# Rebalancing late weight splitting and the expert loop: unit counts, fill schedule, engine order, split result copy

A Trainium2 kernel in raw Bass, reviewed for correctness before it was run.

## The reference

~~~python
import numpy as np
import jax
import jax.numpy as jnp
def _softmax(x, axis=-1):
    return jax.nn.softmax(x, axis=axis)
def _gelu(x):
    return jax.nn.gelu(x, approximate=True)
def _silu(x):
    return jax.nn.silu(x)
def _sigmoid(x):
    return jax.nn.sigmoid(x)
def _layernorm(x, axis=-1, eps=1e-05):
    m = jnp.mean(x, axis=axis, keepdims=True)
    v = jnp.var(x, axis=axis, keepdims=True)
    return (x - m) / jnp.sqrt(v + eps)
def _scatter_add(tgt, idx, src, axis=0):
    return tgt.at[idx].add(src)
def _segment_sum(src, seg, n):
    return jax.ops.segment_sum(src, seg, n)
kernel_name = 'mk_xattn_ffn_d1_seqx_r4_db7af0'
def setup_inputs(seed: int=0):
    np.random.seed(seed)
    _w = jnp.asarray
    def _rec_inputs():
        import jax
        import jax.numpy as jnp
        _rk = jax.random.key(seed)
        x = -0.0005207 + 1.001 * jax.random.normal(jax.random.fold_in(_rk, 1), (8, 256, 256), jnp.float32)
        _lenS = 256 - jax.random.randint(jax.random.fold_in(_rk, 7), (8,), 0, max(1, 256 // 4) + 1, jnp.int32)
        _lenS2 = 77 - jax.random.randint(jax.random.fold_in(_rk, 8), (8,), 0, max(1, 77 // 4) + 1, jnp.int32)
        _ctx_1024P = jax.random.normal(jax.random.fold_in(_rk, 11), (8, 16, 256), jnp.float32)
        _ctx_1024c = jax.random.dirichlet(jax.random.fold_in(_rk, 511), 0.3 * jnp.ones((16,), jnp.float32), (8, 77))
        _ctx_1024t = jnp.einsum('bsk,bkd->bsd', _ctx_1024c, _ctx_1024P)
        _ctx_1024t = _ctx_1024t * jax.lax.rsqrt(jnp.mean(jnp.square(_ctx_1024t)) + 1e-12) * 0.953939
        ctx_1024 = -1.39393e-06 + 0.999914 * (_ctx_1024t + 0.3 * jax.random.normal(jax.random.fold_in(_rk, 611), (8, 77, 256), jnp.float32))
        itok_BxS_0_1023 = jax.random.randint(jax.random.fold_in(_rk, 12), (8, 256), 0, 256, jnp.int32)
        itok_BxS2_0_2047 = jax.random.randint(jax.random.fold_in(_rk, 13), (8, 77), 0, 512, jnp.int32)
        return (x, ctx_1024, itok_BxS_0_1023, itok_BxS2_0_2047)
    x, ctx_1024, itok_BxS_0_1023, itok_BxS2_0_2047 = _rec_inputs()
    def _L0_xattn_setup():
        import jax, jax.numpy as jnp
        import numpy as np
        DIM = 256
        H = 16
        HD = DIM // H
        SCALE = HD ** (-0.5)
        LAMBDA_INIT = 0.1
        EPS = 1e-06
        def _split_heads(x, B, N):
            return x.reshape(B, N, H, HD).transpose(0, 2, 1, 3)
        key0 = jax.random.key(seed)
        ks = jax.random.split(key0, 12)
        B, Nq, Nk = (2, 256, 512)
        w = 0.02
        inp = {'query': jax.random.normal(ks[0], (B, Nq, DIM), jnp.float32), 'key': jax.random.normal(ks[1], (B, Nk, DIM), jnp.float32), 'value': jax.random.normal(ks[2], (B, Nk, DIM), jnp.float32), 'qpos': jax.random.randint(ks[3], (B, Nq), 0, Nq, jnp.int32), 'kpos': jax.random.randint(ks[4], (B, Nk), 0, Nk, jnp.int32), 'q1_w': jax.random.normal(ks[5], (DIM, DIM), jnp.float32) * w, 'q2_w': jax.random.normal(ks[6], (DIM, DIM), jnp.float32) * w, 'kv1_w': jax.random.normal(ks[7], (2 * DIM, DIM), jnp.float32) * w, 'kv2_w': jax.random.normal(ks[8], (2 * DIM, DIM), jnp.float32) * w, 'proj_w': jax.random.normal(ks[9], (DIM, DIM), jnp.float32) * w, 'proj_b': jnp.zeros((DIM,), jnp.float32), 'norm_w': jnp.ones((DIM,), jnp.float32), 'lambda_1': jnp.ones((1, H, 1, 1), jnp.float32), 'lambda_2': jnp.full((1, H, 1, 1), 1.0 - LAMBDA_INIT * (1.0 / 12.0), jnp.float32)}
        return inp
    _L0_xattn_all = _L0_xattn_setup()
    _L0_xattn_in = {k: v for k, v in _L0_xattn_all.items() if k in ('q1_w', 'q2_w', 'kv1_w', 'kv2_w', 'proj_w', 'proj_b', 'norm_w', 'lambda_1', 'lambda_2')}
    del _L0_xattn_all
    def _L0_ffn_setup():
        import jax, jax.numpy as jnp
        import numpy as np
        TOP_K = 2
        key = jax.random.key(seed)
        k1, k2, k3, k4 = jax.random.split(key, 4)
        B, S, H, I, E = (2, 512, 256, 1024, 8)
        return {'hidden_states': jax.random.normal(k1, (B, S, H), jnp.float32), 'gate_w': jax.random.normal(k2, (E, H), jnp.float32) * 0.02, 'gate_up_proj': jax.random.normal(k3, (E, 2 * I, H), jnp.float32) * 0.02, 'down_proj': jax.random.normal(k4, (E, H, I), jnp.float32) * 0.02}
    _L0_ffn_all = _L0_ffn_setup()
    _L0_ffn_in = {k: v for k, v in _L0_ffn_all.items() if k in ('gate_w', 'gate_up_proj', 'down_proj')}
    del _L0_ffn_all
    return {'x': x, 'ctx_1024': ctx_1024, 'itok_BxS_0_1023': itok_BxS_0_1023, 'itok_BxS2_0_2047': itok_BxS2_0_2047, 'L0_xattn_q1_w': _L0_xattn_in['q1_w'], 'L0_xattn_q2_w': _L0_xattn_in['q2_w'], 'L0_xattn_kv1_w': _L0_xattn_in['kv1_w'], 'L0_xattn_kv2_w': _L0_xattn_in['kv2_w'], 'L0_xattn_proj_w': _L0_xattn_in['proj_w'], 'L0_xattn_proj_b': _L0_xattn_in['proj_b'], 'L0_xattn_norm_w': _L0_xattn_in['norm_w'], 'L0_xattn_lambda_1': _L0_xattn_in['lambda_1'], 'L0_xattn_lambda_2': _L0_xattn_in['lambda_2'], 'L0_ffn_gate_w': _L0_ffn_in['gate_w'], 'L0_ffn_gate_up_proj': _L0_ffn_in['gate_up_proj'], 'L0_ffn_down_proj': _L0_ffn_in['down_proj']}
def reference(x, ctx_1024, itok_BxS_0_1023, itok_BxS2_0_2047, L0_xattn_q1_w, L0_xattn_q2_w, L0_xattn_kv1_w, L0_xattn_kv2_w, L0_xattn_proj_w, L0_xattn_proj_b, L0_xattn_norm_w, L0_xattn_lambda_1, L0_xattn_lambda_2, L0_ffn_gate_w, L0_ffn_gate_up_proj, L0_ffn_down_proj):
    import jax
    import jax.numpy as jnp
    def _L0_xattn_ref(query, key, value, qpos, kpos, q1_w, q2_w, kv1_w, kv2_w, proj_w, proj_b, norm_w, lambda_1, lambda_2):
        import jax, jax.numpy as jnp
        import numpy as np
        DIM = 256
        H = 16
        HD = DIM // H
        SCALE = HD ** (-0.5)
        LAMBDA_INIT = 0.1
        EPS = 1e-06
        def _split_heads(x, B, N):
            return x.reshape(B, N, H, HD).transpose(0, 2, 1, 3)
        B, Nq, C = query.shape
        Nk = key.shape[1]
        q1 = _split_heads(query @ q1_w.T, B, Nq)
        q2 = _split_heads(query @ q2_w.T, B, Nq)
        kv1 = (key @ kv1_w.T).reshape(B, Nk, 2, H, HD).transpose(2, 0, 3, 1, 4)
        k1, v1 = (kv1[0], kv1[1])
        kv2 = (key @ kv2_w.T).reshape(B, Nk, 2, H, HD).transpose(2, 0, 3, 1, 4)
        k2 = kv2[0]
        attn1 = jax.nn.softmax(jnp.einsum('bhqd,bhkd->bhqk', q1, k1) * SCALE, axis=-1)
        attn2 = jax.nn.softmax(jnp.einsum('bhqd,bhkd->bhqk', q2, k2) * SCALE, axis=-1)
        lambda_full = lambda_1 - lambda_2 + LAMBDA_INIT
        diff_attn = attn1 - lambda_full * attn2
        x = jnp.einsum('bhqk,bhkd->bhqd', diff_attn, v1)
        x = x.transpose(0, 2, 1, 3).reshape(B, Nq, C)
        xf = x.astype(jnp.float32)
        xf = xf * jax.lax.rsqrt(jnp.mean(xf * xf, axis=-1, keepdims=True) + EPS) * norm_w
        x = xf.astype(x.dtype)
        return x @ proj_w.T + proj_b
    def _L0_ffn_ref(hidden_states, gate_w, gate_up_proj, down_proj):
        import jax, jax.numpy as jnp
        import numpy as np
        TOP_K = 2
        B, S, H = hidden_states.shape
        E = gate_w.shape[0]
        x = hidden_states.reshape(-1, H)
        T = x.shape[0]
        probs = jax.nn.softmax(x @ gate_w.T, axis=-1)
        w, idx = jax.lax.top_k(probs, TOP_K)
        w = w / jnp.sum(w, axis=-1, keepdims=True)
        combine = jnp.zeros((T, E), x.dtype).at[jnp.arange(T)[:, None], idx].add(w)
        def step(acc, inputs):
            gup, dn, ce = inputs
            g, u = jnp.split(x @ gup.T, 2, axis=-1)
            acc = acc + ce[:, None] * (jax.nn.silu(g) * u @ dn.T)
            return (acc, None)
        out, _ = jax.lax.scan(step, jnp.zeros_like(x), (gate_up_proj, down_proj, combine.T))
        return out.reshape(B, S, H)
    x = x + _L0_xattn_ref(_layernorm(x, axis=-1), ctx_1024, ctx_1024, itok_BxS_0_1023, itok_BxS2_0_2047, L0_xattn_q1_w, L0_xattn_q2_w, L0_xattn_kv1_w, L0_xattn_kv2_w, L0_xattn_proj_w, L0_xattn_proj_b, L0_xattn_norm_w, L0_xattn_lambda_1, L0_xattn_lambda_2)
    x = x + _L0_ffn_ref(_layernorm(x, axis=-1), L0_ffn_gate_w, L0_ffn_gate_up_proj, L0_ffn_down_proj)
    return x
_drawn_inputs = setup_inputs
def setup_inputs(seed=0):
    import zlib
    import numpy as np
    out = dict(_drawn_inputs(seed))
    spreads = {'L0_xattn_proj_b': (0.0, 0.1),
     'L0_xattn_norm_w': (1.0, 0.2),
     'L0_xattn_lambda_1': (1.0, 0.2),
     'L0_xattn_lambda_2': (0.9916666746139526, 0.2)}
    factors = {'L0_xattn_q1_w': 3.952,
     'L0_xattn_q2_w': 8.0,
     'L0_xattn_kv2_w': 8.0,
     'L0_ffn_gate_w': 7.746}
    for name, (base, spread) in spreads.items():
        noise = np.random.default_rng([zlib.crc32(name.encode()), seed]).standard_normal(out[name].shape)
        drawn = base * np.exp(spread * noise) if base else spread * noise
        out[name] = jnp.asarray(drawn.astype(out[name].dtype))
    for name, factor in factors.items():
        out[name] = (out[name] * factor).astype(out[name].dtype)
    return out
~~~

## The kernel before

This version passed the check below.

Parts that the change does not touch are left out, as marked.

~~~python
from contextlib import ExitStack
import numpy as np
import concourse.bass as bass
from concourse import mybir
F32 = mybir.dt.float32
BF16 = mybir.dt.bfloat16
F16 = mybir.dt.float16
I32 = mybir.dt.int32
U32 = mybir.dt.uint32
ALU = mybir.AluOpType
ACT = mybir.ActivationFunctionType
AX = mybir.AxisListType
P = 128
B, S, D = 8, 256, 256
SK = 77
H, HD = 16, 16
E, FF = 8, 1024
T = B * S
TT = T // P
TPB = S // P
KC = D // P
FC = FF // P
CAP = 512
SUB = CAP // P
NS = (2 * T + E * (CAP - 1)) // CAP
NTP = NS * SUB
CANDS = (288, 304, 320, 352, 384, 448, CAP)
NM = (T - 1) // CANDS[0]
SCALE = HD ** -0.5
VW = HD + 1
W1N, W2N = KC * 2 * FF, FC * D
EW = 2 * (W1N + W2N)
CH = 1024
NCH = (W1N + W2N) // CH
EARLY = 4
STG = 2
ATT = [*range(EARLY * NCH), E * NCH - 2, E * NCH - 1]
LATE = [(n, half * CH // 2) for n in range(EARLY * NCH, E * NCH - 2) for half in range(2)]
LSTG = 4
UNITS = (2, 10, 3, 1, 1)
NU = sum(UNITS) + 5
JL = 4
RG = 4
def moe_attention_kernel(nc, x, ctxT, wqT, wkT, wvT, projT, proj_b, norm_w, lam1, lam2, gateT, w1, w2, out):
    ctx = ExitStack()
    with ctx:
        def sb(name, shape, dt):
            return ctx.enter_context(nc.sbuf_tensor(name, shape, dt))
        def sem(name):
            return ctx.enter_context(nc.semaphore(name))
        WE = sb("WE", [P, E, EW], BF16)
        FB = sb("FB", [P, 26624 // 2], BF16)
        identf = sb("identf", [P, P], F32)
        ident = identf[:, :].bitcast(BF16).rearrange("p (n two) -> p n two", two=2)[:, :, 1]
        slot_tok = sb("slot_tok", [P, NTP], I32)
        slot_w = sb("slot_w", [P, NTP], F32)
        slot_at = sb("slot_at", [1, 2 * NS], I32)
        def carver(flat, limit):
            at = [0]
            def take(n, dt=F32, parts=P):
                size = n * (2 if dt in (BF16, F16) else 4) // 2
                size += size % 2
                v = flat[0:parts, at[0]:at[0] + size]
                at[0] += size
                assert at[0] <= limit, (at[0], limit)
                return v if dt == BF16 else v.bitcast(dt)
            return take
        late = WE[:, EARLY:E, :].rearrange("p e n -> p (e n)")
# ... lines 69 to 74 left out
        VWP = H * VW + 16
# ... lines 76 to 164 left out
        banks = ctx.enter_context(nc.psum_tensor("bank", [P, 8, 512], F32))
# ... lines 166 to 169 left out
        QROWS = 3 * HD + 2
        qd = [nc.dram_tensor(f"q_parts{p}", [2, QROWS, H, S], BF16, kind="Internal").ap() for p in range(2)]
        kd = nc.dram_tensor("k_parts", [2, 3 * HD, H, B * SK], BF16, kind="Internal").ap()
        xs = nc.dram_tensor("x_parts", [T + SUB * P, 2 * D], BF16, kind="Internal").ap()
        wd = nc.dram_tensor("w_parts", [P, 2 * W2N], BF16, kind="Internal").ap()
# ... lines 175 to 243 left out
        slots_ready = sem("slots_ready")
        bank_ready = sem("bank_ready")
        rconst_ready = sem("rconst_ready")
        xgt_mm = sem("xgt_mm")
        xgT_ready = sem("xgT_ready")
        xg_turned = [sem(f"xg_turned{p}") for p in range(2)]
        g_mm = sem("g_mm")
        sil_ready = sem("sil_ready")
        h_ready = sem("h_ready")
        hi_ready = sem("hi_ready")
        lo_ready = sem("lo_ready")
        d_mm = sem("d_mm")
        yT_ready = sem("yT_ready")
        yt_mm = sem("yt_mm")
        y_ready = sem("y_ready")
        dve_step = sem("dve_step")
        pool_step = sem("pool_step")
        kst_in = [[sem(f"kst_in{p}{half}") for half in range(2)] for p in range(2)]
        qst_in = [[sem(f"qst_in{p}{half}") for half in range(2)] for p in range(2)]
        xm_out = [sem(f"xm_out{p}") for p in range(2)]
        x2_out = [sem(f"x2_out{p}") for p in range(2)]
        stage_in = [sem(f"stage_in{p}") for p in range(STG)]
        split_out = sem("split_out")
        parked_in = sem("parked_in")
        late_in = [sem(f"late_in{p}") for p in range(LSTG)]
        late_hi = sem("late_hi")
        neg_ready = sem("neg_ready")
# ... lines 271 to 277 left out
        PE_PLAN = (
            ("DT", 0, -1), ("S", 2, 0), ("SC", 2, 1), ("S", 3, 0), ("X2", 0, -2), ("SC", 3, 1), ("S", 4, 0), ("S", 5, 0), ("PV", 0, 0),
            ("OT", 0, -1), ("S", 6, 0), ("S", 7, 0), ("SC", 4, 1), ("SC", 5, 1), ("DT", 1, -1), ("PJ", 0, -1), ("SC", 6, 1), ("S", 8, 0),
            ("S", 9, 0), ("SC", 7, 1), ("PV", 1, 0), ("XT", 0, 3), ("LG", 0, -2), ("SC", 8, 1), ("SC", 9, 1), ("X2", 1, -2), ("S", 10, 0),
            ("S", 11, 0), ("SC", 10, 1), ("Q", 0, 3), ("SC", 11, 1), ("OT", 1, -1), ("S", 12, 0), ("PV", 2, 0), ("S", 13, 0), ("PJ", 1, -1),
            ("MT", 0, 1), ("S", 14, 0), ("S", 15, 0), ("LG", 1, -2), ("Q", 1, 3), ("PV", 3, 0), ("SC", 0, 2), ("S", 0, 1), ("S", 1, 1), ("SC", 1, 2))
        ACT_PLAN = (
            ("E", 1, 0), ("E", 2, 0), ("E", 3, 0), ("C2", 0, -2), ("XH", 0, -2), ("E", 4, 0), ("E", 5, 0), ("OC", 0, -1), ("E", 6, 0), ("E", 7, 0),
            ("SQ", 0, -1), ("OS", 0, 0), ("H", 2, 0), ("E", 8, 0), ("E", 9, 0), ("OS", 1, 0), ("XC", 0, 3), ("H", 0, 1), ("XH", 1, -2), ("E", 10, 0),
            ("E", 11, 0), ("SQ", 1, -1), ("C2", 1, -2), ("QH", 0, 3), ("OC", 1, -1), ("E", 12, 0), ("E", 13, 0), ("OS", 2, 0), ("MC", 0, 1),
            ("E", 14, 0), ("E", 15, 0), ("H", 1, 1), ("QH", 1, 3), ("OS", 3, 0), ("E", 0, 1))
        DVE_PLAN = (
# ... lines 290 to 293 left out
        POOL_PLAN = (
            ("L", 9, -1), ("L", 10, -1), ("L", 11, -1), ("L", 0, 0), ("RM", 1, -2), ("L", 1, 0), ("L", 2, 0), ("R2", 0, -2), ("R2", 1, -2),
            ("L", 3, 0), ("RS", 0, 3), ("L", 4, 0), ("L", 5, 0), ("L", 6, 0), ("L", 7, 0), ("RS", 1, 3), ("RM", 0, -1), ("L", 8, 0))
        SP_PLAN = (
            ("QI", 1, 1), ("OX", 0, -3), ("OX", 1, -3), ("W", 2, 0), ("QOH", 0, 2), ("OO", 0, -2), ("XD", 0, -1), ("QOL", 0, 2), ("W", 0, 1),
            ("OO", 1, -2), ("QOH", 1, 2), ("QOL", 1, 2), ("XA", 0, 4), ("W", 1, 1), ("QI", 0, 2), ("SH", 0, 1))
        FIRST = {"XT": 3, "XC": 3, "Q": 2, "QH": 2, "QL": 2, "QOH": 2, "QOL": 2, "QI": 2, "LS": 3, "RS": 3, "LN": 3, "XA": 4, "SC": 1,
                 "MX": 1, "W": 0}
        SPLIT_FIRST = 2
# ... lines 303 to 307 left out
        def piece_of(b, w):
            n = SPLIT_FIRST + 3 * b + w
            return n if n < len(ATT) else None
        def score_group(g):
            u, t = g // 2, g % 2
# ... lines 313 to 332 left out
        def _(sp):
# ... lines 334 to 357 left out
            def park_piece(n):
                sp.wait_ge(w_lo, 4 * (n + 1))
                for i in range(2):
                    o = i * W2N + (n - EARLY * NCH) * CH
                    sp.dma_start(wd[:, o:o + CH], split[n % 2][:, i, :]).then_inc(split_out, 16)
            def load_late(j):
                n, at = LATE[j]
                if j < LSTG:
                    sp.wait_ge(pv_mm, H * B)
                elif j < LSTG + NU:
                    sp.wait_ge(diff_mm, j - LSTG + 1)
                else:
                    sp.wait_ge(late_lo, j - LSTG - NU + 1)
                if j == NU:
                    sp.wait_ge(xgt_mm, SUB)
                sp.dma_start(late_stage[j % LSTG], piece(n)[0][:, at:at + CH // 2]).then_inc(late_in[j % LSTG], 16)
            def stack_out(dst, r, parts, a, done):
                rows = dst[a, r * HD:(r + 1) * HD].rearrange("d (j half) n -> j d (half n)", half=2)
# ... lines 376 to 444 left out
            for kind, i, b in steps(SP_PLAN):
# ... lines 446 to 454 left out
                if kind == "SH":
                    shifts(b)
                if kind == "XD":
                    if b > 0:
                        sp.wait_ge(xm1_ready, TPB * b)
                    sp.dma_start(xd, x[b * S:(b + 1) * S, :].rearrange("(t p) n -> p t n", p=P)).then_inc(xd_in, 16)
                if kind == "OO":
                    sp.wait_ge(xm_ready, TPB * b + i + 1)
                    sp.dma_start(out[r:r + P, :], xmid[:, i, :]).then_inc(xm_out[i], 16)
                if kind == "OO" and TPB * b + i == TT - TPB - 2:
                    for j in range(LSTG):
                        load_late(j)
                if kind == "OX" and TPB * b + i == TT - TPB:
                    for j in range(LSTG, 2 * LSTG):
                        load_late(j)
                if kind == "OX":
                    sp.wait_ge(x2l_ready, TPB * b + i + 1)
                    sp.dma_start(xs[r:r + P, :], x2s[:, i].rearrange("p s n -> p (s n)")).then_inc(x2_out[i], 16)
                if kind == "W" and piece_of(b, i) is not None and piece_of(b, i) >= SPLIT_FIRST + STG:
                    load_piece(piece_of(b, i))
            for n in range(EARLY * NCH, len(ATT)):
                park_piece(n)
            def turn_tile(s, i):
                c = SUB * s + i
                sp.wait_ge(xg_in[c % 2], 16 * (c // 2))
                if s >= 2:
                    sp.wait_ge(g_mm, FC * (s - 1))
                sp.dma_start(xgT[s % 2][:, :, i * P:(i + 1) * P], xg[c % 2].rearrange("p (k f) -> p k f", k=4), transpose=True).then_inc(xg_turned[c % 2], 16)
            def park_in():
                sp.wait_ge(split_out, 64)
                sp.wait_ge(late_lo, len(LATE) - NU)
                sp.dma_start(WE[:, E - 1, 2 * W1N:EW], wd).then_inc(parked_in, 16)
            due = [max(0, 2 * (j - NU - LSTG + 1)) for j in range(len(LATE))]
            for j in range(2 * LSTG, NU):
                load_late(j)
            for s in range(NS - 1):
                if s == E - 2:
                    park_in()
                for half in range(2):
                    for i in range(2):
                        turn_tile(s + 1, 2 * half + i)
                    for j in range(NU, len(LATE)):
                        if FC * s + (0, 3)[half] <= due[j] < FC * s + (3, FC)[half]:
                            load_late(j)
        @block.gpsimd
        def _(pool):
# ... lines 501 to 514 left out
            def routing_constants():
# ... lines 516 to 520 left out
                nc.gpsimd.iota(r_tok, [[P, TT]], base=1, channel_multiplier=1, allow_small_or_imprecise_dtypes=True).then_inc(rconst_ready, 1)
                nc.gpsimd.iota(r_pad.rearrange("p (s i) -> p s i", i=SUB), [[0, NS], [P, SUB]], base=T + 1, channel_multiplier=1, allow_small_or_imprecise_dtypes=True).then_inc(rconst_ready, 1)
                nc.gpsimd.affine_select(out=r_before, in_=r_ones, compare_op=ALU.is_gt, fill=0.0, base=0,
                                        pattern=[[1, P]], channel_multiplier=-1).then_inc(rconst_ready, 1)
# ... lines 525 to 568 left out
            def gather(c):
# ... lines 570 to 573 left out
                pool.indirect_dma_start(out=gathered(c), out_offset=None, in_=xs,
                                        in_offset=bass.IndirectOffsetOnAxis(ap=slot_tok[:, c:c + 1].bitcast(U32), axis=0),
                                        ).then_inc((xg_first if 2 <= c < 4 else xg_in)[c % 2], 16)
            def scatter(c):
                pool.wait_ge(y_ready, c + 1)
# ... lines 579 to 603 left out
        def _(act):
            def hi_part(n):
                act.wait_ge(stage_in[n % STG], 16 * (n // STG + 1))
                if n == EARLY * NCH:
                    act.wait_ge(v_ready, B)
                    act.wait_ge(kd_out, 16 * 6)
                nc.scalar.activation(parts(n)[0], stage[n % STG], ACT.Copy).then_inc(w_hi, 1)
            def xnT_copy(b):
                act.wait_ge(xt_mm, b + 1)
                if 2 * b > 0:
                    act.wait_ge(q_mm, 2 * b)
                nc.scalar.activation(xnT.rearrange("p k n -> p (k n)"), A6[:, :], ACT.Copy).then_inc(xnT_ready, 1)
            def q_hi(b, a):
                act.wait_ge(q_mm, 2 * b + a + 1)
                if 96 * b > 0:
                    act.wait_ge(qd_out, 96 * b)
                nc.scalar.activation(qh[:, 2 * a:2 * a + 2, :].rearrange("p m n -> p (m n)"), (A6, A7)[a][:, :], ACT.Copy).then_inc(qh_ready, 1)
            def mt_copy(b):
                act.wait_ge(mt_mm, b + 1)
                if 32 * b > 0:
                    act.wait_ge(m_in, 32 * b)
                nc.scalar.activation(mT[0:64, :], A6[0:64, 0:S // 2].bitcast(BF16), ACT.Copy).then_inc(mT_ready, 1)
            def exp(b, h):
                n = b * H + h
# ... lines 628 to 631 left out
            def ots_copy(b, g):
                act.wait_ge(pv_mm, H * b + 4 * g + 4)
                if TPB * b > 0:
                    act.wait_ge(dt_mm, TPB * b)
                nc.scalar.activation(ots[:, g, :], ot_bank[:, :], ACT.Copy).then_inc(ots_ready, 1)
            def square(n, i):
                act.wait_ge(o_ready, n + 1)
# ... lines 639 to 641 left out
            def oT_copy(n):
                act.wait_ge(otr_mm, n + 1)
                if n > 0:
                    act.wait_ge(pj_mm, n)
                nc.scalar.activation(oT, A5[:, 0:KC * P], ACT.Copy).then_inc(oT_ready, 1)
            def x2_hi(b, i):
                act.wait_ge(x2_ready, TPB * b + i + 1)
                if b > 0:
                    act.wait_ge(x2_out[i], 16 * b)
                nc.scalar.activation(x2s[:, i, 0, :], x2[:, i, :], ACT.Copy).then_inc(x2h_ready, 1)
            def x2T_copy(n):
                act.wait_ge(x2t_mm, n + 1)
                if n > 0:
                    act.wait_ge(lg_mm, n)
                nc.scalar.activation(x2T, A7[:, 0:KC * P], ACT.Copy).then_inc(x2T_ready, 1)
            xnT_copy(0)
            for m in range(4):
                act.wait_ge(kv_mm, m + 1)
                for n in range(2):
                    w = B * SK // 2
                    nc.scalar.activation(kh[:, m, n * w:(n + 1) * w], bank[2 * m + n][:, 0:w], ACT.Copy, scale=SCALE).then_inc(kh_ready, 1)
            for a in range(2):
                q_hi(0, a)
# ... lines 665 to 669 left out
            xnT_copy(2)
            def late_hi_part(j):
                act.wait_ge(late_in[j % LSTG], 16 * (j // LSTG + 1))
                nc.scalar.activation(late_parts(j)[0], late_stage[j % LSTG], ACT.Copy).then_inc(late_hi, 1)
            def difference(j):
                act.wait_ge(diff_mm, j + 1)
                nc.scalar.activation(late_parts(j)[1], bank[(3, 4)[j % 2]][:, :], ACT.Copy).then_inc(diff_ready, 1)
            act.wait_ge(kd_out, 16 * 6)
            for kind, i, b in steps(ACT_PLAN):
# ... lines 679 to 687 left out
                if kind == "MC":
                    mt_copy(b)
                if kind == "SQ":
                    square(n, i)
                if kind == "OC":
                    oT_copy(n)
                if kind == "XH":
                    x2_hi(b, i)
                if kind == "C2":
                    x2T_copy(n)
                if kind == "H" and piece_of(b, i) is not None:
                    hi_part(piece_of(b, i))
                if (kind, n) == ("XH", TT - 3):
                    late_hi_part(0)
                    late_hi_part(1)
                if (kind, n) == ("SQ", TT - 1):
                    difference(0)
                if (kind, n) == ("C2", TT - 3):
                    late_hi_part(2)
                if (kind, n) == ("OC", TT - 1):
                    difference(1)
                    late_hi_part(3)
                if (kind, n) == ("C2", TT - 2):
                    difference(2)
                if (kind, n) == ("XH", TT - 2):
                    late_hi_part(4)
                if (kind, n) == ("XH", TT - 1):
                    difference(3)
            def xgT_copy(s, half):
                act.wait_ge(xgt_mm, SUB * s + 2 * half + 2)
                if s >= 2:
                    act.wait_ge(g_mm, FC * (s - 1))
                nc.scalar.activation(xgT[s % 2][:, :, 2 * half * P:2 * (half + 1) * P].rearrange("p c (i n) -> p i c n", i=2),
                                     in_bank[:, :].bitcast(BF16).rearrange("p (i c n) -> p i c n", i=2, c=4), ACT.Copy).then_inc(xgT_ready, 1)
            late_hi_part(5)
            for j in range(4, NU):
                if j == 5:
                    act.wait_ge(route_d, 1)
                    nc.scalar.activation(r_exp, r_diff, ACT.Exp).then_inc(route_a, 1)
                if j == NU - 2:
                    xgT_copy(0, 0)
                if j == NU - 1:
                    xgT_copy(0, 1)
                difference(j)
                if j + 2 < NU:
                    late_hi_part(j + 2)
            def silu(k):
                act.wait_ge(g_mm, k + 1)
                if k >= 2:
                    act.wait_ge(lo_ready, k - 1)
                nc.scalar.activation(hid[k % 2], up_bank[k % 2][0][:, :], ACT.Silu).then_inc(sil_ready, 1)
            def hidden_hi(k):
                act.wait_ge(h_ready, k + 1)
                if k >= 3:
                    act.wait_ge(d_mm, k - 2)
                nc.scalar.activation(hT[k % 3][:, 0, :], hid[k % 2], ACT.Copy).then_inc(hi_ready, 1)
            def yT_copy(s):
                act.wait_ge(d_mm, FC * (s + 1))
                if s > 0:
                    act.wait_ge(yt_mm, 2 * s)
                for kc in range(KC):
                    nc.scalar.activation(yT[:, kc, :], y_bank[kc][:, :], ACT.Copy).then_inc(yT_ready, 1)
            act.wait_ge(idx_ready, 1)
            for s in range(NS):
                for c in range(FC):
                    k = FC * s + c
                    silu(k)
                    if k > 0:
                        hidden_hi(k - 1)
                    if c == 1 and s > 0:
                        yT_copy(s - 1)
                    if k % 2 == 1 and NU + k // 2 < len(LATE):
                        late_hi_part(NU + k // 2)
            hidden_hi(FC * NS - 1)
            yT_copy(NS - 1)
        @block.vector
        def _(dve):
            count = [0]
            def step(ins):
                count[0] += 1
                ins.then_inc(dve_step, 1)
                dve.wait_ge(dve_step, count[0])
            def ln1_stats_of(b):
                dve.wait_ge(xa_in, 16 * (b + 1))
                for t in range(TPB):
# ... lines 773 to 805 left out
            def maxima(b, g):
                t, heads = score_group(g)
                k = len(heads)
                dve.wait_ge(sc_mm, 12 * b + g + 1)
                nc.vector.tensor_reduce(mx[:, t, :, heads[0]:heads[0] + k].rearrange("p a h -> p h a"),
                                        sc_bank[g % 2][:, 0:2 * SK * k].rearrange("p (h a k) -> p h a k", a=2, k=SK), AX.X, ALU.max).then_inc(mx_ready, 1)
            def negate(b):
                dve.wait_ge(mx_ready, 12 * (b + 1))
# ... lines 814 to 839 left out
            for kind, i, b in steps(DVE_PLAN):
# ... lines 841 to 887 left out
                if kind == "LC":
# ... lines 889 to 892 left out
                    if n == TT - 1:
                        dve.wait_ge(rconst_ready, 7 + len(CANDS))
                        nc.vector.tensor_copy(r_cols, r_iota.unsqueeze(2).broadcast_to([P, P, JL]))
                        for c in range(2):
# ... lines 897 to 902 left out
            dve.wait_ge(lg_ready, TT)
            dve.wait_ge(rconst_ready, 7 + len(CANDS))
            prev = logits
            for c, m in ((0, r_m1), (1, r_m2)):
# ... lines 907 to 929 left out
            J = len(CANDS)
# ... lines 931 to 935 left out
            step(nc.vector.tensor_tensor(r_extra, r_extra, bc(r_fits, E), ALU.mult))
            step(nc.vector.tensor_reduce(r_nt, r_extra.rearrange("p j e -> p e j"), AX.X, ALU.max))
            step(nc.vector.tensor_scalar(r_nt, r_nt, 1.0, None, ALU.add))
            step(nc.vector.tensor_tensor_scan(r_end, r_one8, r_nt, 0.0, ALU.mult, ALU.add))
# ... lines 940 to 960 left out
            step(nc.vector.tensor_copy(r_pos, halves(r_posi)))
            dve.wait_ge(w_lo, 4 * len(ATT))
            for q in range(RG):
                G = 2 * TT // JL // RG
# ... lines 965 to 975 left out
            nc.vector.tensor_tensor(slot_w[:, :], r_tab[:, 1, :], r_tab[:, 2, :], ALU.add)
            every = lambda v: v.unsqueeze(1).broadcast_to([P, NS, E])
            slot_no = bc(r_iota[:, 0:NS], E)
            step(nc.vector.tensor_tensor(r_past, slot_no, every(r_end), ALU.is_ge))
            step(nc.vector.tensor_reduce(r_exf, r_past, AX.X, ALU.add))
            step(nc.vector.tensor_scalar(slot_at[:, 0:NS], r_exf[0:1, :], float(E - 1), float(EW), ALU.min, ALU.mult))
            step(nc.vector.tensor_tensor(r_here, slot_no, every(r_start), ALU.is_ge))
            step(nc.vector.tensor_tensor(r_here, r_here, r_past, ALU.subtract))
# ... lines 984 to 987 left out
            step(nc.vector.tensor_tensor(r_left, r_left, every(r_size), ALU.min))
            step(nc.vector.tensor_tensor(r_left, r_left, r_here, ALU.mult))
            step(nc.vector.tensor_reduce(r_lenf, r_left, AX.X, ALU.add))
            nc.vector.tensor_scalar(slot_at[:, NS:2 * NS], r_lenf[0:1, :], 1.0, float(CAP), ALU.max, ALU.min).then_inc(slots_ready, 1)
            for n in range(3):
                nc.vector.memset(bank[n][:, :], 0.0).then_inc(bank_ready, 1)
            def hidden(k):
                dve.wait_ge(sil_ready, k + 1)
                nc.vector.tensor_tensor(hid[k % 2], hid[k % 2], up_bank[k % 2][1][:, :], ALU.mult).then_inc(h_ready, 1)
            def hidden_lo(k):
                dve.wait_ge(hi_ready, k + 1)
                nc.vector.tensor_tensor(hT[k % 3][:, 1, :], hid[k % 2], hT[k % 3][:, 0, :], ALU.subtract).then_inc(lo_ready, 1)
            def result(c):
                dve.wait_ge(yt_mm, c // 2 + 1)
                if c >= 2:
                    dve.wait_ge(y_out[c % 2], 16 * (c // 2))
                nc.vector.tensor_scalar(y_sb[c % 2], turn_bank[:, c % 2 * D:(c % 2 + 1) * D], slot_w[:, c:c + 1], None, ALU.mult).then_inc(y_ready, 1)
            def late_lo_part(j):
                dve.wait_ge(late_hi, j + 1)
                hi, lo = late_parts(j)
                nc.vector.tensor_tensor(lo, late_stage[j % LSTG], hi, ALU.subtract).then_inc(late_lo, 1)
            for s in range(NS):
                for c in range(FC):
                    k = FC * s + c
                    hidden(k)
                    if k > 0:
                        hidden_lo(k - 1)
                    if k % 2 == 0 and k > 0 and NU + k // 2 - 1 < len(LATE):
                        late_lo_part(NU + k // 2 - 1)
                    if c in (4, 5, 7) and s > 0:
                        result(SUB * (s - 1) + (4, 5, 7).index(c))
                    if c == 0 and s > 1:
                        result(SUB * (s - 1) - 1)
            hidden_lo(FC * NS - 1)
            for c in range(SUB * (NS - 1) - 1, NTP):
                result(c)
        @block.tensor
        def _(pe):
            taken = {5: None, 6: None, 7: None}
            def bank_for(n, sem_name, value):
                if taken[n]:
                    pe.wait_ge(*taken[n])
                taken[n] = (sem_name, value)
                return bank[n]
            pe.wait_ge(const_ready, 1)
            def transposed_x(b):
                pe.wait_ge(xn_ready, TPB * (b + 1))
                A = bank_for(6, xnT_ready, b + 1)
# ... lines 1036 to 1039 left out
            def queries(b, a):
                pe.wait_ge(wq_in, 16 * KC)
                pe.wait_ge(xnT_ready, b + 1)
                A = bank_for(6 + a, ql_ready, 2 * b + a + 1)
# ... lines 1044 to 1049 left out
            def scores_for_max(b, g):
                t, heads = score_group(g)
                if g == 0:
                    pe.wait_ge(kl_ready, 4)
                if g % 4 == 0 and g < 8:
                    pe.wait_ge(qst_in[b % 2][g // 4], 32 * (b // 2 + 1))
                    pe.wait_ge(kst_in[b % 2][g // 4], 32 * (b // 2 + 1) + (32 if b % 2 == 0 else 0))
                if 12 * b + g - 1 > 0:
                    pe.wait_ge(mx_ready, 12 * b + g - 1)
# ... lines 1059 to 1062 left out
            def transposed_max(b):
                pe.wait_ge(mneg_ready, b + 1)
                A = bank_for(6, mT_ready, b + 1)
# ... lines 1066 to 1090 left out
            def heads_to_tokens(n, i):
                pe.wait_ge(ots_ready, 4 * (n // TPB) + 4)
                for a in range(2):
                    A = bank_for(5 + a, o_ready, n + 1)
# ... lines 1095 to 1098 left out
            def turned(src, src_sem, n, done, bank_no, taken_by):
                pe.wait_ge(src_sem, n + 1)
                A = bank_for(bank_no, taken_by, n + 1)
# ... lines 1102 to 1104 left out
            def product(src, src_sem, n, weights, width, done, bank_no, taken_by):
                pe.wait_ge(src_sem, n + 1)
                A = bank_for(bank_no, taken_by, n + 1)
# ... lines 1108 to 1141 left out
            unit = [0]
            def differences(n):
                for j in range(unit[0], unit[0] + n):
                    if j == 0:
# ... lines 1146 to 1150 left out
                    to = bank[(3, 4)[j % 2]][:, :]
                    nc.tensor.matmul(to, identf[:, :], late_stage[j % LSTG], start=True, stop=False)
                    nc.tensor.matmul(to, nident, late_parts(j)[0], start=False, stop=True).then_inc(diff_mm, 1)
                unit[0] += n
            for kind, i, b in steps(PE_PLAN):
# ... lines 1156 to 1166 left out
                if kind == "MT":
                    transposed_max(b)
                if kind == "DT":
                    heads_to_tokens(n, i)
                if kind == "OT":
                    turned(o_sb[:, i, :], o_ready, n, otr_mm, 5, oT_ready)
                if kind == "PJ":
                    product(oT, oT_ready, n, pj_sb, D, pj_mm, 7, xm1_ready)
                if kind == "X2":
                    turned(x2[:, i, :], x2_ready, n, x2t_mm, 7, x2T_ready)
                if kind == "LG":
                    product(x2T, x2T_ready, n, gate_sb, E, lg_mm, 5, lg_ready)
                if (kind, n) in (("PJ", TT - 2), ("OT", TT - 1), ("LG", TT - 3), ("X2", TT - 2), ("X2", TT - 1)):
                    differences(1)
            differences(UNITS[0])
            pe.wait_ge(route_m, 1)
            mask = r_mask.rearrange("p e t -> p (e t)")
            nc.tensor.matmul(bank[0][:, 0:P], r_before, mask, start=True, stop=True)
            nc.tensor.matmul(bank[1][:, 0:P], r_ones, mask, start=True, stop=True).then_inc(route_mm, 1)
            for j in range(2 * TT):
                if j % (2 * TT // RG) == 0:
                    if j == 0:
                        differences(UNITS[1])
                    pe.wait_ge(route_t, 4 * (j // (2 * TT // RG) + 1))
                g, o = j // JL, j % JL
                ins = nc.tensor.matmul(bank[2][:, 0:3 * NTP], oneh[:, g, :, o], rtab[:, g, :, :, o].rearrange("p k n -> p (k n)"),
# ... lines 1193 to 1196 left out
            def turned_rows(s, half):
                if 2 * s + half > 0:
                    pe.wait_ge(xgT_ready, 2 * s + half)
                for i in range(2):
                    n = 2 * s + half
                    if n == 1:
                        pe.wait_ge(xg_first[i], 16)
                    else:
                        pe.wait_ge(xg_in[i], 16 * (n if n else 1))
                    A = in_bank[:, 256 * i:256 * (i + 1)].bitcast(BF16)
                    rows = gathered(SUB * s + 2 * half + i)
                    for c in range(4):
                        ins = nc.tensor.transpose(A[:, c * P:(c + 1) * P], rows[:, c * P:(c + 1) * P], ident[:, :])
                    ins.then_inc(xgt_mm, 1)
            clamped = "the vector engine bounds the table by min and max before it stores it"
            def slot_table():
                _, v = nc.values_load_multi_w_load_instructions(slot_at[0:1, :], engines=[pe.engine], min_val=0, max_val=(E - 1) * EW,
                                                                skip_runtime_bounds_check_because=clamped)
                return v[0:NS], [nc.s_assert_within(n, 1, CAP, skip_runtime_bounds_check_because=clamped) for n in v[NS:2 * NS]]
            def set_length(s):
                pe.move_shape([long[s % 2]], [[(1, length[s])]])
            def up(s, c, at):
                k = FC * s + c
                if c == 0:
                    if s == 0:
                        pe.wait_ge(xgT_ready, 2)
                    else:
                        for i in range(2):
                            pe.wait_ge(xg_turned[i], 32 * s)
                    if s == EARLY:
                        pe.wait_ge(diff_ready, NU)
                    if EARLY < s < E:
                        pe.wait_ge(late_lo, min((s - EARLY + 1) * 2 * NCH, len(LATE)) - NU)
                    if s == E - 1:
                        pe.wait_ge(parked_in, 16)
                if k >= 2:
                    pe.wait_ge(h_ready, k - 1)
                terms = [(kc, wpart, part) for kc in range(KC) for wpart, part in ((0, 0), (0, 1), (1, 0))]
                for gu in range(2):
                    to = up_bank[k % 2][gu][:, :].shape_from_register(long[s % 2])
                    for z, (kc, wpart, part) in enumerate(terms):
                        o = wpart * W1N + kc * 2 * FF + gu * FF + c * P
                        ins = nc.tensor.matmul(to, wf[:, bass.ds(at + o, P)], xgT[s % 2][:, 2 * part + kc, :].shape_from_register(long[s % 2]),
                                               start=(z == 0), stop=(z == len(terms) - 1))
                ins.then_inc(g_mm, 1)
            def down(s, c, at):
                k = FC * s + c
                pe.wait_ge(lo_ready, k + 1)
                for kc in range(KC):
                    if c == 0 and s > 0:
                        pe.wait_ge(yT_ready, KC * (s - 1) + kc + 1)
                    to = y_bank[kc][:, :].shape_from_register(long[s % 2])
                    for wpart, part in ((0, 0), (0, 1), (1, 0)):
                        o = 2 * W1N + wpart * W2N + c * D + kc * P
                        first = c == 0 and wpart == 0 and part == 0
                        last = c == FC - 1 and wpart == 1
                        ins = nc.tensor.matmul(to, wf[:, bass.ds(at + o, P)], hT[k % 3][:, part, :].shape_from_register(long[s % 2]),
                                               start=first, stop=last, skip_group_check=True)
                ins.then_inc(d_mm, 1)
            def turned_result(s, half):
                pe.wait_ge(yT_ready, KC * (s + 1))
                if 2 * s + half > 0:
                    pe.wait_ge(y_ready, 2 * (2 * s + half))
                for i in range(2):
                    r = (2 * half + i) * P
                    for kc in range(KC):
                        ins = nc.tensor.transpose(turn_bank[:, i * D + kc * P:i * D + (kc + 1) * P], yT[:, kc, r:r + P], identf[:, :])
                ins.then_inc(yt_mm, 1)
            differences(UNITS[2])
            pe.wait_ge(idx_ready, 1)
            turned_rows(0, 0)
            differences(UNITS[3])
            turned_rows(0, 1)
            differences(UNITS[4])
            pe.wait_ge(slots_ready, 1)
            at, length = slot_table()
            set_length(0)
            pe.wait_ge(bank_ready, 3)
            pe.wait_ge(w_lo, 4 * EARLY * NCH)
            for s in range(NS):
                for c in range(FC):
                    up(s, c, at[s])
                    if c >= 2:
                        down(s, c - 2, at[s])
                    elif s > 0:
                        down(s - 1, FC - 2 + c, at[s - 1])
                    if c in (3, 6) and s > 0:
                        turned_result(s - 1, c // 6)
                    if c == 3 and s + 1 < NS:
                        set_length(s + 1)
            down(NS - 1, FC - 2, at[NS - 1])
            down(NS - 1, FC - 1, at[NS - 1])
            turned_result(NS - 1, 0)
            turned_result(NS - 1, 1)
_SHAPES = {"x": (T, D), "ctxT": (D, B * SK), "wqT": (D, 2 * D), "wkT": (D, 2 * D), "wvT": (D, D), "projT": (D, D),
           "proj_b": (D,), "norm_w": (D, 1), "lam1": (H,), "lam2": (H,), "gateT": (D, E), "w1": (E, P, W1N), "w2": (E, P, W2N)}
def kernel(**inputs):
# ... lines 1294 to 1300 left out
    arrays = {
# ... lines 1302 to 1312 left out
        "w1": a["L0_ffn_gate_up_proj"].transpose(0, 2, 1).reshape(E, KC, P, 2 * FF).transpose(0, 2, 1, 3).reshape(E, P, W1N),
        "w2": a["L0_ffn_down_proj"].transpose(0, 2, 1).reshape(E, FC, P, D).transpose(0, 2, 1, 3).reshape(E, P, W2N),
    }
    nc = _bacc.Bacc("TRN2", target_bir_lowering=False, num_devices=1, dynamic_dma_scratch_size=4096)
    args = [nc.dram_tensor(n, shape, F32, kind="ExternalInput").ap() for n, shape in _SHAPES.items()]
    out = nc.dram_tensor("out", (T + SUB * P, D), F32, kind="ExternalOutput").ap()
# ... lines 1319 to 1322 left out
~~~

## The change

The change takes the late-weight difference units out of the attention tail and regroups them around routing and the first gather, so 19 units run before the expert loop. The remaining 25 half pieces are split inside the expert loop at trips listed in `FILL`, with the loads' due trips taken from the same list. In the expert loop each trip now finishes the previous chunk's hi/lo split before starting the next silu and multiply. The copy of the down-projection result is shared: ScalarE takes one half and VectorE the other, each with its own semaphore.

~~~diff
--- before.py
+++ after.py
@@ -36,10 +36,11 @@
 STG = 2
 ATT = [*range(EARLY * NCH), E * NCH - 2, E * NCH - 1]
 LATE = [(n, half * CH // 2) for n in range(EARLY * NCH, E * NCH - 2) for half in range(2)]
 LSTG = 4
-UNITS = (2, 10, 3, 1, 1)
-NU = sum(UNITS) + 5
+UNITS = (3, 10, 4, 1, 1)
+NU = sum(UNITS)
+FILL = [*range(1, FC), *(FC * s + c for s in range(1, E) for c in (2, 3, 6))]
 JL = 4
 RG = 4
 def moe_attention_kernel(nc, x, ctxT, wqT, wkT, wvT, projT, proj_b, norm_w, lam1, lam2, gateT, w1, w2, out):
     ctx = ExitStack()
@@ -252,9 +253,9 @@
         h_ready = sem("h_ready")
         hi_ready = sem("hi_ready")
         lo_ready = sem("lo_ready")
         d_mm = sem("d_mm")
-        yT_ready = sem("yT_ready")
+        yT_ready = [sem(f"yT{kc}_ready") for kc in range(KC)]
         yt_mm = sem("yt_mm")
         y_ready = sem("y_ready")
         dve_step = sem("dve_step")
         pool_step = sem("pool_step")
@@ -463,11 +464,8 @@
                     sp.dma_start(out[r:r + P, :], xmid[:, i, :]).then_inc(xm_out[i], 16)
                 if kind == "OO" and TPB * b + i == TT - TPB - 2:
                     for j in range(LSTG):
                         load_late(j)
-                if kind == "OX" and TPB * b + i == TT - TPB:
-                    for j in range(LSTG, 2 * LSTG):
-                        load_late(j)
                 if kind == "OX":
                     sp.wait_ge(x2l_ready, TPB * b + i + 1)
                     sp.dma_start(xs[r:r + P, :], x2s[:, i].rearrange("p s n -> p (s n)")).then_inc(x2_out[i], 16)
                 if kind == "W" and piece_of(b, i) is not None and piece_of(b, i) >= SPLIT_FIRST + STG:
@@ -483,10 +481,10 @@
             def park_in():
                 sp.wait_ge(split_out, 64)
                 sp.wait_ge(late_lo, len(LATE) - NU)
                 sp.dma_start(WE[:, E - 1, 2 * W1N:EW], wd).then_inc(parked_in, 16)
-            due = [max(0, 2 * (j - NU - LSTG + 1)) for j in range(len(LATE))]
-            for j in range(2 * LSTG, NU):
+            due = [FILL[j - NU - LSTG] if j >= NU + LSTG else 0 for j in range(len(LATE))]
+            for j in range(LSTG, NU):
                 load_late(j)
             for s in range(NS - 1):
                 if s == E - 2:
                     park_in()
@@ -696,33 +694,18 @@
                 if kind == "C2":
                     x2T_copy(n)
                 if kind == "H" and piece_of(b, i) is not None:
                     hi_part(piece_of(b, i))
-                if (kind, n) == ("XH", TT - 3):
-                    late_hi_part(0)
-                    late_hi_part(1)
-                if (kind, n) == ("SQ", TT - 1):
-                    difference(0)
-                if (kind, n) == ("C2", TT - 3):
-                    late_hi_part(2)
-                if (kind, n) == ("OC", TT - 1):
-                    difference(1)
-                    late_hi_part(3)
-                if (kind, n) == ("C2", TT - 2):
-                    difference(2)
-                if (kind, n) == ("XH", TT - 2):
-                    late_hi_part(4)
-                if (kind, n) == ("XH", TT - 1):
-                    difference(3)
             def xgT_copy(s, half):
                 act.wait_ge(xgt_mm, SUB * s + 2 * half + 2)
                 if s >= 2:
                     act.wait_ge(g_mm, FC * (s - 1))
                 nc.scalar.activation(xgT[s % 2][:, :, 2 * half * P:2 * (half + 1) * P].rearrange("p c (i n) -> p i c n", i=2),
                                      in_bank[:, :].bitcast(BF16).rearrange("p (i c n) -> p i c n", i=2, c=4), ACT.Copy).then_inc(xgT_ready, 1)
-            late_hi_part(5)
-            for j in range(4, NU):
-                if j == 5:
+            late_hi_part(0)
+            late_hi_part(1)
+            for j in range(NU):
+                if j == 1:
                     act.wait_ge(route_d, 1)
                     nc.scalar.activation(r_exp, r_diff, ACT.Exp).then_inc(route_a, 1)
                 if j == NU - 2:
                     xgT_copy(0, 0)
@@ -744,21 +727,20 @@
             def yT_copy(s):
                 act.wait_ge(d_mm, FC * (s + 1))
                 if s > 0:
                     act.wait_ge(yt_mm, 2 * s)
-                for kc in range(KC):
-                    nc.scalar.activation(yT[:, kc, :], y_bank[kc][:, :], ACT.Copy).then_inc(yT_ready, 1)
+                nc.scalar.activation(yT[:, 0, :], y_bank[0][:, :], ACT.Copy).then_inc(yT_ready[0], 1)
             act.wait_ge(idx_ready, 1)
             for s in range(NS):
                 for c in range(FC):
                     k = FC * s + c
-                    silu(k)
                     if k > 0:
                         hidden_hi(k - 1)
+                    silu(k)
                     if c == 1 and s > 0:
                         yT_copy(s - 1)
-                    if k % 2 == 1 and NU + k // 2 < len(LATE):
-                        late_hi_part(NU + k // 2)
+                    if k in FILL[0:len(LATE) - NU]:
+                        late_hi_part(NU + FILL.index(k))
             hidden_hi(FC * NS - 1)
             yT_copy(NS - 1)
         @block.vector
         def _(dve):
@@ -996,8 +978,13 @@
                 nc.vector.tensor_tensor(hid[k % 2], hid[k % 2], up_bank[k % 2][1][:, :], ALU.mult).then_inc(h_ready, 1)
             def hidden_lo(k):
                 dve.wait_ge(hi_ready, k + 1)
                 nc.vector.tensor_tensor(hT[k % 3][:, 1, :], hid[k % 2], hT[k % 3][:, 0, :], ALU.subtract).then_inc(lo_ready, 1)
+            def yT_copy(s):
+                dve.wait_ge(d_mm, FC * (s + 1))
+                if s > 0:
+                    dve.wait_ge(yt_mm, 2 * s)
+                nc.vector.tensor_copy(yT[:, 1, :], y_bank[1][:, :]).then_inc(yT_ready[1], 1)
             def result(c):
                 dve.wait_ge(yt_mm, c // 2 + 1)
                 if c >= 2:
                     dve.wait_ge(y_out[c % 2], 16 * (c // 2))
@@ -1008,18 +995,21 @@
                 nc.vector.tensor_tensor(lo, late_stage[j % LSTG], hi, ALU.subtract).then_inc(late_lo, 1)
             for s in range(NS):
                 for c in range(FC):
                     k = FC * s + c
-                    hidden(k)
                     if k > 0:
                         hidden_lo(k - 1)
-                    if k % 2 == 0 and k > 0 and NU + k // 2 - 1 < len(LATE):
-                        late_lo_part(NU + k // 2 - 1)
+                    hidden(k)
+                    if c == 1 and s > 0:
+                        yT_copy(s - 1)
                     if c in (4, 5, 7) and s > 0:
                         result(SUB * (s - 1) + (4, 5, 7).index(c))
                     if c == 0 and s > 1:
                         result(SUB * (s - 1) - 1)
+                    if k in FILL[0:len(LATE) - NU]:
+                        late_lo_part(NU + FILL.index(k))
             hidden_lo(FC * NS - 1)
+            yT_copy(NS - 1)
             for c in range(SUB * (NS - 1) - 1, NTP):
                 result(c)
         @block.tensor
         def _(pe):
@@ -1175,10 +1165,8 @@
                 if kind == "X2":
                     turned(x2[:, i, :], x2_ready, n, x2t_mm, 7, x2T_ready)
                 if kind == "LG":
                     product(x2T, x2T_ready, n, gate_sb, E, lg_mm, 5, lg_ready)
-                if (kind, n) in (("PJ", TT - 2), ("OT", TT - 1), ("LG", TT - 3), ("X2", TT - 2), ("X2", TT - 1)):
-                    differences(1)
             differences(UNITS[0])
             pe.wait_ge(route_m, 1)
             mask = r_mask.rearrange("p e t -> p (e t)")
             nc.tensor.matmul(bank[0][:, 0:P], r_before, mask, start=True, stop=True)
@@ -1243,9 +1231,9 @@
                 k = FC * s + c
                 pe.wait_ge(lo_ready, k + 1)
                 for kc in range(KC):
                     if c == 0 and s > 0:
-                        pe.wait_ge(yT_ready, KC * (s - 1) + kc + 1)
+                        pe.wait_ge(yT_ready[kc], s)
                     to = y_bank[kc][:, :].shape_from_register(long[s % 2])
                     for wpart, part in ((0, 0), (0, 1), (1, 0)):
                         o = 2 * W1N + wpart * W2N + c * D + kc * P
                         first = c == 0 and wpart == 0 and part == 0
@@ -1253,9 +1241,10 @@
                         ins = nc.tensor.matmul(to, wf[:, bass.ds(at + o, P)], hT[k % 3][:, part, :].shape_from_register(long[s % 2]),
                                                start=first, stop=last, skip_group_check=True)
                 ins.then_inc(d_mm, 1)
             def turned_result(s, half):
-                pe.wait_ge(yT_ready, KC * (s + 1))
+                for kc in range(KC):
+                    pe.wait_ge(yT_ready[kc], s + 1)
                 if 2 * s + half > 0:
                     pe.wait_ge(y_ready, 2 * (2 * s + half))
                 for i in range(2):
                     r = (2 * half + i) * P
~~~

## The check

The check is the build for the chip, then a run in the instruction-level simulator with its race detector on. The run must end, and the outputs must be finite and agree with the reference within bounds. The ways it can end:

A. it passes
B. a data race: two accesses to the same memory (SBUF, PSUM or DRAM) that nothing orders, a PSUM bank conflict among them
C. a semaphore race: a wait that different increments can meet, or an increment or clear that is not ordered with a wait and can change what the wait sees
D. deadlock or hang: instructions wait on each other for ever, whether the build finds the cycle, the simulator stops, or the run times out
E. NaN or inf turns up in an output or on the way
F. wrong values: finite, but they differ from the reference by more than the check allows
G. a read of memory that was never written or still holds another tile's data, or an access out of bounds
H. the build refuses the kernel: no space, an operand or instruction that the hardware rules do not allow, or a check of the builder such as low-precision accumulation
I. the chip stops the program with an error

## The review, before the run

**Constants.** NS=15, FC=8, `LATE` has 44 entries and LSTG=4. NU goes from 22 to 19. `UNITS` sums to 19, so PE issues differences 0-2, 3-12, 13-16, 17 and 18. `FILL` has 28 entries and 25 are used, the last at k=54.

**Stage ring, safe.**
- Loads 4..22 wait `diff_mm` 1..19, and loads 23..43 wait `late_lo` 1..21.
- Each wait names the last reader of the same `j % LSTG` buffer.
- `late_in` for j=19 expects 80, which is loads 3, 7, 11, 15 and 19.

**Readiness of experts, safe.**
- Slot 4 waits `diff_ready` 19.
- Slots 5, 6 and 7 wait `late_lo` 5, 17 and 25, reached at k=5, 34 and 54.

**Hang before the loop, none found.**
- ACT does `difference(0)` and `late_hi_part(2)` before it waits for `route_d`.
- PE unit 2 needs only those two, so PE reaches `route_m`.
- `xgT_copy` at j=17 and j=18 matches `turned_rows` before units 17 and 18.

**Hang in the loop, one residue.**
- The last load, j=43, is due at 43, in SP trip s=5. That is before `park_in` at s=6.
- `park_in` now holds SP until DVE reaches k=54, so the turns of tile 7 wait for that.
- By then DVE needs scatters only up to 19. A Pool order that puts gather 30 before scatter 19 would close a cycle. That order is not shown and seems unlikely.

**Reordered silu and hidden, safe.** `hidden_hi(k-1)` needs `hidden(k-1)`, which needs only `silu(k-1)`. `silu(k)` waits `lo_ready` k-1, which DVE gives in trip k-1. The `hid` and `hT` reuse waits are unchanged.

**Split yT copy, safe.**
- Each half waits `d_mm` 8(s+1) and `yt_mm` 2s.
- PE waits `yT_ready[kc]` for s before it restarts that bank, and s+1 of both before the transposes.
- At the tail, DVE copies yT before `result(55)`, and `turned_result(14, 0)` needs 56 results. This is consistent.
- Arithmetic is unchanged.

**Earlier overwrites of attention or routing scratch, safe.** Every pre-loop late write now sits at the same point or later, and entries 19-21 move into the expert loop.

**Banks 3 and 4 at the hand-over to the expert loop: least trust.** Unit j uses `bank[(3, 4)[j % 2]]`, and ACT reads it in `difference(j)`.

At j == NU-1, ACT runs `xgT_copy(0, 1)` first and `difference(NU-1)` after it. PE enters `up(0)` on `xgT_ready` >= 2, `slots_ready`, `bank_ready` and `w_lo`. So `xgT_ready` covers ACT's reads up to unit NU-2, and nothing covers unit NU-1. The only `diff_ready` wait in the loop is `if s == EARLY`.

`up(1)` has no bank wait either, because `if k >= 2` guards the `h_ready` wait. From `up(2)` on, `h_ready` reaches back through `silu(0)` to ACT's last difference.

With NU=22 the uncovered unit was 21, in bank 4, while bank 3 (unit 20) was covered. With NU=19 the uncovered unit is 18, in bank 3. The parity has flipped.

The bank map is not shown, so it must be inferred:
- The old version passed, so bank 4 is not an up bank.
- DVE zeroes banks 0, 1 and 2 only, and the differences fill bank 3 completely. This fits `up_bank` = banks (0,1) and (2,3), with the y banks after them.

Under that map, `up(1)` with gu=1 writes bank 3 while ACT's copy of unit 18 has no ordering to it. If banks 3 and 4 were both y banks, `lo_ready` would order them and the change would be clean.

The Trainium skill's PSUM page says the chip does not arbitrate two engines on one bank and quadrant, so a semaphore has to. In practice ACT probably finishes first, since PE still waits for the slot table. A race detector looks for an order, though, and none is visible.

Chances: A 27, B 60, C 2, D 6, E 1, F 2, G 1, H 1, I 0.
Forecast: B.

## The result

The version failed with a data race.

~~~text
PsumBankConflict: PSUM bank conflict (core 0): PE WRITE(bank) and the earlier Activation READ(bank) both use PSUM bank 3, partitions 0-31, and nothing orders them: the earlier instruction is Activation instruction #331 and engine PE is only synchronized with Activation instructions through #330. Two engines may not access one 2048-byte PSUM bank within the same 32-partition quadrant at the same time, reads included and whether or not their bytes overlap (here partitions 0-127 on Activation and 0-127 on PE): the bank is one single-ported RAM per partition and the hardware does not arbitrate. On trn2 the NEFF runs to completion and NRT reports TRAINIUM_NC_ERROR_TYPE_PSUM_COLLISION (NRT_EXEC_COMPLETED_WITH_ERR, code 1004), a colliding read can return corrupted data and a colliding Activation or DVE write is mostly dropped; measured for every pairing of a PE write, an Activation read or write and a DVE read or write in one block, clean across quadrants and across banks. Order the two with a semaphore wait, or put them on different banks. (neuron-cc's scheduler fences such pairs, in a pass concourse does not run; Tile serializes the accesses to each PSUM bank.)
Prior Instruction I-2572 : ACT Activation wait:S[diff_mm]>=19 out=[dt.bfloat16@WE_set+68608:[[98304, 128], [1, 512]]] in=[dt.float32@bank_set+1536:[[4096, 128], [1, 512]], 0, 1, 0] func=ActivationFunctionType.Copy  update:S[diff_ready]++1
Current Instruction I-7114 :  PE Matmult out=[dt.float32@bank_set+1536:[[4096, 128], [1, 512]]$shape0] in=[dt.bfloat16@FB_set+1024:[[13312, 128], [1, 512]]$shape0, dt.bfloat16@WE_set:R[PE_tmp_7112][[98304, 128], [1, 128]]] start_tensor_calc=True stop_tensor_calc=False tile_size=(128, 128) tile_position=(0, 0) 
~~~

## The repair

A later version passed the same check. Against the failing version:

~~~diff
--- before.py
+++ after.py
@@ -1205,24 +1205,24 @@
                 pe.move_shape([long[s % 2]], [[(1, length[s])]])
             def up(s, c, at):
                 k = FC * s + c
                 if c == 0:
                     if s == 0:
                         pe.wait_ge(xgT_ready, 2)
                     else:
                         for i in range(2):
                             pe.wait_ge(xg_turned[i], 32 * s)
-                    if s == EARLY:
-                        pe.wait_ge(diff_ready, NU)
                     if EARLY < s < E:
                         pe.wait_ge(late_lo, min((s - EARLY + 1) * 2 * NCH, len(LATE)) - NU)
                     if s == E - 1:
                         pe.wait_ge(parked_in, 16)
+                if k == 1:
+                    pe.wait_ge(diff_ready, NU)
                 if k >= 2:
                     pe.wait_ge(h_ready, k - 1)
                 terms = [(kc, wpart, part) for kc in range(KC) for wpart, part in ((0, 0), (0, 1), (1, 0))]
                 for gu in range(2):
                     to = up_bank[k % 2][gu][:, :].shape_from_register(long[s % 2])
                     for z, (kc, wpart, part) in enumerate(terms):
                         o = wpart * W1N + kc * 2 * FF + gu * FF + c * P
                         ins = nc.tensor.matmul(to, wf[:, bass.ds(at + o, P)], xgT[s % 2][:, 2 * part + kc, :].shape_from_register(long[s % 2]),
                                                start=(z == 0), stop=(z == len(terms) - 1))
~~~

## Which parts matter

Each of these was run through the same check:

- only the part of the repair at lines 1214 to 1215 (from `if s == EARLY:`) of the failing version: failed with a data race, as before
- only the part of the repair at lines 1220 to 1220 (from `if k >= 2:`) of the failing version: passed the check

## Why

**The accesses.** The prior instruction waits `diff_mm` >= 19 and increments `diff_ready`, so it is `difference(18)`, ACT's copy out of the last unit. It reads `bank_set+1536`, and 1536 / 512 is bank 3, which matches `bank[(3, 4)[j % 2]]` for even j. The current instruction is a PE matmul with `start_tensor_calc=True` into the same bank, with a register-held shape and weight offset as in `up`.

**What ACT has signalled by then.** At j == NU-1 = 18, ACT issues `xgT_copy(0, 1)` and then `difference(18)`. No `late_hi_part` falls between. So `xgT_copy(0, 1)` is directly before the copy, which fits "only synchronized with Activation instructions through #330" against #331.

**What PE waits for.**
- PE issues unit 18 in `differences(UNITS[4])`.
- It then waits `slots_ready`, `bank_ready` and `w_lo`.
- `up(0)` waits `xgT_ready` >= 2, which `xgT_copy(0, 1)` satisfies. The copy of unit 18 comes after that.
- `up(1)` waits for nothing, because `if k >= 2` guards `h_ready`.
- `up(2)` waits `h_ready` >= 1. That reaches back through `hidden(0)` and `silu(0)` to every earlier ACT instruction.
- The only `diff_ready` wait in `up` was under `if s == EARLY`, at k = 32.

Only `up(0)` and `up(1)` can therefore conflict. A wait placed at k == 1 comes too late for `up(0)`, yet it passes, so the writer is `up(1)`.

**Why the old version passed.** With NU = 22 the last unit was 21, which is odd and in bank 4. Unit 20, in bank 3, was copied before `xgT_copy(0, 1)` and so was covered by `xgT_ready` >= 2. With NU = 19 the last unit is 18, which is even. The unguarded copy moved to bank 3, which `up(1)` writes. The hand-over lines themselves did not change; `UNITS` and `NU` did.

**The repair.** The lines that cure it are

`if k == 1:`
`    pe.wait_ge(diff_ready, NU)`

The 19 differences raise `diff_ready` to 19 only once the last copy is complete. The wait stands before `up(1)`'s first matmul, so it orders the read before the write. It is a real order, not a silenced check. It cannot lock: ACT's `difference(18)` needs `diff_mm` 19, and PE issues that unit earlier in its own stream. This part alone passed.

Removing the wait at `s == EARLY` is tidying. Alone it failed as before. With the k == 1 wait in place the old wait is already satisfied when slot 4 begins.

**Not settled.** The definition of `up_bank` is left out, so whether bank 3 is the gate or the up half of k = 1 is not shown. Other possible cures, such as an even NU or issuing `difference(NU - 1)` before `xgT_copy(0, 1)`, are not run.

## On a chip

It can do harm: the Trainium skill's PSUM page says the hardware neither arbitrates nor stalls, so an overlap can end with status 1004 and the ACT read may return wrong data, here the low parts of a late expert's weights. Whether the two overlap in time on a chip is not shown; PE still waits for the slot table and runs `up(0)` in between, so the harm depends on timing.

## The review in hindsight

The review was right, in letter, bank, reader and writer. The deciding step was to ask which ACT instruction each PE wait reaches: "`xgT_ready` covers ACT's reads up to unit NU-2, and nothing covers unit NU-1." It also put numbers on the alternation, 21 in bank 4 before and 18 in bank 3 after, and found that `up(1)` has no wait of its own.

It had to infer the bank map. It did so from the old version passing and from `nc.vector.memset(bank[n][:, :], 0.0)` over banks 0 to 2, and marked the result as an inference. The tool confirms bank 3. That the write is the gu=1 half remains unproved.

It also named the case in which the change would be clean, both banks being y banks, and kept 27 for a pass. No real flaw was found in the argument.

## What to carry to other kernels

When a count of work items changes and the items alternate between PSUM banks by parity, recompute which bank the last item uses and who next writes that bank. Find the wait that covers the last item's reader; a wait on an instruction issued just before that reader does not cover it. Check the first trips of the following loop by hand, because waits guarded by `k >= 2` leave trips 0 and 1 to whatever came before. A hand-over that passed may have been safe only because of the old parity.
